# A change to a kernel

A Trainium2 kernel in raw Bass for eight cores. Each change is traced through the code before it is run; then its result is given, and at the end why.

## The inputs

From the reference program:

~~~python
kernel_name = 'mk_decoder_postln_d1_seqx_r4_79f5b9'
~~~

The reference program's inputs, by name, type and shape, before any split over the cores:

~~~text
x: float32 [8, 256, 256]
ctx_1024: float32 [8, 256, 256]
mask_BxSxS2_ik0: int32 [8, 256, 256]
L0_attn_ln_w: float32 [2, 256]
L0_attn_ln_b: float32 [2, 256]
L0_attn_in_proj_w: float32 [2, 1024, 256]
L0_attn_conv_w: float32 [2, 512, 4]
L0_attn_conv_b: float32 [2, 512]
L0_attn_x_proj_w: float32 [2, 48, 512]
L0_attn_dt_proj_w: float32 [2, 512, 16]
L0_attn_dt_proj_b: float32 [2, 512]
L0_attn_A_log: float32 [2, 512, 16]
L0_attn_D_skip: float32 [2, 512]
L0_attn_out_proj_w: float32 [2, 256, 512]
L0_attn_norm_f_w: float32 [256]
L0_attn_norm_f_b: float32 [256]
L0_xattn_w_q: float32 [256, 256]
L0_xattn_w_k: float32 [256, 256]
L0_xattn_w_v: float32 [256, 256]
L0_xattn_w_o: float32 [256, 256]
L0_xattn_b_o: float32 [256]
L0_ffn_w1: float32 [1024, 256]
L0_ffn_conv_w: float32 [1024, 1, 3]
L0_ffn_conv_b: float32 [1024]
L0_ffn_w2: float32 [256, 1024]
~~~

## The kernel

This version passes the check below. Parts that the changes do not touch are left out, as marked.

~~~python
from contextlib import ExitStack
import numpy as np
import concourse.bass as bass
from concourse import mybir
F32 = mybir.dt.float32
BF16 = mybir.dt.bfloat16
I32 = mybir.dt.int32
ALU = mybir.AluOpType
ACT = mybir.ActivationFunctionType
AX = mybir.AxisListType
CORES = 8
P = 128
B, L, D = 8, 256, 256
KD = D // P
LAYERS = 2
E = 2 * D
KE = E // P
# ... lines 18 to 21 left out
W = P
TILES = L // W
VISITS = LAYERS * TILES
PAIRS_N = N // 2
UNITS_N = PAIRS_N * KE // 2
QUARTERS = 4
QUARTER = UNITS_N // QUARTERS
# ... lines 29 to 40 left out
HEADS = 16
DK = D // HEADS
HALF = P // DK
PAIRS = HEADS // 2
# ... lines 45 to 47 left out
H = 4 * D
KH = H // P
# ... lines 50 to 56 left out
W_LNW = W_X_IN + KD * E
# ... lines 58 to 61 left out
W_X = W_Z + KD * E
# ... lines 63 to 202 left out
def decoder_block(nc, ctx, d):
    def sb(name, shape, dt=F32):
        return ctx.enter_context(nc.sbuf_tensor(name, shape, dt))
    def sem(name):
        return ctx.enter_context(nc.semaphore(name))
# ... lines 208 to 211 left out
    dtw = [sb(f"dtw{k}", [R + 1, E]) for k in range(LAYERS)]
# ... lines 213 to 231 left out
    gated = sb("gated", [P, E])
    gT = sb("gT", [P, KE, W])
    xc = [sb(f"xc{k}", [P, KE, W]) for k in range(2)]
    zs = [sb(f"zs{k}", [P, E]) for k in range(2)]
    dt = [sb(f"dt{k}", [P, KE, W]) for k in range(2)]
    dtx = [sb(f"dtx{k}", [P, KE, W]) for k in range(2)]
    dtxT = [sb(f"dtxT{k}", [P, E]) for k in range(2)]
    b_diag = [sb(f"b_diag{k}", [P, HALF_N, W]) for k in range(2)]
    b_rows = [sb(f"b_rows{k}", [P, HALF_N, W]) for k in range(2)]
    c_rows = [sb(f"c_rows{k}", [P, N, W]) for k in range(2)]
    first_decay = sb("first_decay", [P, PAIRS_N, KE, 2])
    carry = sb("carry", [P, PAIRS_N, KE, 2])
    decay = [sb(f"decay{k}", [P, 2, 2, W]) for k in range(DECAYS)]
    state = sb("state", [P, UNITS_N, 2 * 2, W])
    u_sb = [sb(f"u_sb{k}", [P, 2, 2, W]) for k in range(2)]
    weighted = [sb(f"weighted{k}", [P, 2, 2, W]) for k in range(RING)]
    words = lambda a: a[:, :, :].rearrange("p n l -> p (n l)")
    early = words(c_rows[1])
    wk = early[:, 0:KD * D].rearrange("p (k c) -> p k c", k=KD)
    wv = early[:, KD * D:2 * KD * D].rearrange("p (k c) -> p k c", k=KD)
    ctxT = early[:, 2 * KD * D:3 * KD * D].rearrange("p (k l) -> p k l", k=KD)
    mask = early[:, 3 * KD * D:4 * KD * D].bitcast(I32)
    state_words = state[:, :, :, :].rearrange("p s c l -> p (s c l)")
    w = [state_words[:, (2 * k + 1) * W_FFN:(2 * k + 2) * W_FFN] for k in range(2)]
    wq_wo = sb("wq_wo", [P, 2, KD, D])
    rows = sb("rows", [P, 3, D])
    taps = sb("taps", [P, KH, TAPS + 1])
    wq = [sb(f"ffn_wq{k}", [P, W_FFN], BF16) for k in range(2)]
    kx = sb("kx", [P, KD, 2, L])
    parity = sb("parity", [P, 2])
    va = sb("va", [P, TILES, HEADS, DK + 1])
    off = sb("off", [P, TILES, L], BF16)
    keep = sb("keep", [P, TILES])
# ... lines 265 to 270 stand in the diff
    ln_var = sb("ln_var", [P, 4, TILES])
    ln_rstd = sb("ln_rstd", [P, 4, TILES])
    rstd_keep = sb("rstd_keep", [P, TILES])
    negmax = [sb(f"negmax{k}", [P, 2]) for k in range(AHEAD)]
    recip = sb("recip", [P, TILES, HEADS])
    abs_sum = sb("abs_sum", [P, 2])
    w_mean = sb("w_mean", [P, 2])
    w_recip = sb("w_recip", [P, 2])
    amax = sb("amax", [P, 2, TILES])
    scale = sb("scale", [P, 2, TILES])
    factor = sb("factor", [P, 2, TILES])
    by_tile = lambda a: a.rearrange("p (t c) -> p t c", t=TILES)
    probs = [words(c_rows[0])[:, k * 2 * L:(k + 1) * 2 * L].rearrange("p (h l) -> p h l", h=2) for k in range(AHEAD)]
    pT = [sb(f"pT{k}", [P, 2, TILES, P]) for k in range(AHEAD)]
    xf = by_tile(words(b_diag[0])[:, 0:TILES * D])
    xq = by_tile(words(b_diag[0])[:, TILES * D:])
    x1 = by_tile(words(b_rows[0])[:, 0:TILES * D])
    f_out = by_tile(words(b_rows[0])[:, TILES * D:])
    xs = by_tile(words(dt[0]))
    qT = [dtxT[0][:, t * D:(t + 1) * D].rearrange("p (k q) -> p k q", k=KD) for t in range(TILES)]
    o = words(xc[0])[:, 0:D].rearrange("p (h c) -> p h c", h=HEADS)
    oT = xc[0][:, 2:4, :]
    xqT = zs[0][:, 0:D].rearrange("p (k q) -> p k q", k=KD)
    f_xq = by_tile(zs[0][:, D:].bitcast(BF16))
    f_xqT = words(sp_ln)[:, 0:L].bitcast(BF16).rearrange("p (t k q) -> p t k q", t=TILES, k=KD)
    diag = sp_exp[:, 0:TILES, :]
    factor_row = sp_exp[:, TILES:2 * TILES, :]
    y = state_words[:, 0:KH * L].rearrange("p (k l) -> p k l", k=KH)
    at = KH * L
    hidden = state_words[:, at:at + KH * (L + 2)].rearrange("p (k l) -> p k l", k=KH)
    at += KH * (L + 2)
    yq = state_words[:, at:at + KH * L // 2].bitcast(BF16).rearrange("p (k l) -> p k l", k=KH)
    at += KH * L // 2
# ... lines 304 to 308 left out
    y_ps = [ctx.enter_context(nc.psum_tensor(f"y_ps{k}", [P, E], F32)) for k in range(2)]
    u_ps = [ctx.enter_context(nc.psum_tensor(f"u_ps{k}", [P, 2 * 2 * W], F32)) for k in range(2)]
    bank = [ctx.enter_context(nc.psum_tensor(f"bank{k}", [P, E], F32)) for k in range(2)]
# ... lines 312 to 353 left out
    ln_ready = sem("ln_ready")
    small_ready = sem("small_ready")
    square_ready = sem("square_ready")
    sp_sum = sem("sp_sum")
# ... lines 358 to 395 left out
    ln_var_ready = [sem(f"ln_var_ready{k}") for k in range(4)]
    ln_rstd_ready = [sem(f"ln_rstd_ready{k}") for k in range(4)]
# ... lines 398 to 425 left out
    amax_ready = sem("amax_ready")
# ... lines 427 to 439 left out
    hidden_conv_ready = sem("hidden_conv_ready")
    silu_ready = sem("silu_ready")
    fold_step = sem("fold_step")
    amax_ch_ready = sem("amax_ch_ready")
    amaxT_ready = sem("amaxT_ready")
    amax2_ready = sem("amax2_ready")
    scale2_ready = sem("scale2_ready")
    diag2_ready = sem("diag2_ready")
    row2_ready = sem("row2_ready")
    scaled_ready = sem("scaled_ready")
# ... lines 450 to 463 left out
    def gate_bank(v):
        return u_ps if v == VISITS - 1 else bank
    def half_bank(half):
        return bank[1 - half]
    def q_bank(t):
        return u_ps if t else [y_ps[0][:, k * D:(k + 1) * D] for k in range(2)]
# ... lines 470 to 481 left out
    def pair_bank(t, u):
        return ((d_bank + bank + u_ps + d_bank)[u] if t else bank[u % 2])
    def settled(t):
        return slice(t * (P - 1), P - 1 + t * (P + 1))
    with nc.Block() as block:
        @block.sync
        def _(sp):
# ... lines 489 to 495 left out
            for k, half in enumerate(("ffn_w1", "ffn_w2")):
                sp.dma_start(w[k].rearrange("p (k h) -> p k h", k=(KD, KH)[k]),
                             d[half].rearrange("(k p) h -> p k h", p=P)).then_inc(ffn_loaded[k], 16)
            sp.dma_start(skip_diag[0][:, :, :], d["skip_diag"][0]).then_inc(skip_diag_loaded[0], 16)
            sp.dma_start(ctxT, d["ctxT"]).then_inc(ctx_loaded, 16)
            for k, tile_of, loaded in ((1, wk, wk_loaded), (2, wv, wv_loaded)):
                sp.dma_start(tile_of, d["wa"][k].rearrange("(k p) c -> p k c", p=P)).then_inc(loaded, 16)
            sp.dma_start(mask.rearrange("p (t l) -> p t l", t=TILES),
                         d["mask"].rearrange("(t p) c -> p t c", p=P)).then_inc(mask_loaded, 16)
            for v in range(VISITS):
                sp.wait_ge(rows_ready, v + 1)
                sp.dma_start(d["bc_rows"][v], low_rows[XB:XR, :]).then_inc(rows_stored, 16)
                sp.wait_ge(rows_stored, 16 * v + 16)
                after(sp, own_input_ready, UNITS_N // 2 * (v - 1))
                sp.dma_start(b_rows[v % 2][:, :, :],
                             d["bc_rows"][v][HALF_N:N].unsqueeze(0).to_broadcast([P, HALF_N, W])).then_inc(b_rows_loaded, 16)
                after(sp, weigh_done, UNITS_N * (v - 1))
                if v == 1:
                    sp.wait_ge(v_ps_ready, 1)
                    sp.wait_ge(off_ready, 1)
                sp.dma_start(c_rows[v % 2][:, :, :],
                             d["bc_rows"][v][N:2 * N].unsqueeze(0).to_broadcast([P, N, W])).then_inc(c_rows_loaded, 16)
                if v == 0:
                    load_first(1)
                    sp.dma_start(skip_diag[1][:, :, :], d["skip_diag"][1]).then_inc(skip_diag_loaded[1], 16)
                    for k in range(LAYERS):
                        sp.dma_start(w_out[k][:, :, :], d["w_out"][k].rearrange("(k p) c -> p k c", p=P)).then_inc(w_out_loaded[k], 16)
                    sp.dma_start(rows[:, :, :], d["rows"]).then_inc(rows_loaded, 16)
                    sp.dma_start(taps[:, :, :], d["taps"]).then_inc(taps_loaded, 16)
                    for k, place, loaded in ((0, 0, wq_loaded), (3, 1, wo_loaded)):
                        sp.dma_start(wq_wo[:, place], d["wa"][k].rearrange("(k p) c -> p k c", p=P)).then_inc(loaded, 16)
                if v == 1:
                    sp.wait_ge(conv_ready, 2 * TILES)
                    sp.dma_start(conv_diag[:, :, :], d["tap_diag"]).then_inc(tap_diag_loaded, 16)
            for t in range(TILES):
                sp.wait_ge(f_out_ready, t + 1)
                sp.dma_start(d["out"][t * P:(t + 1) * P, :], f_out[:, t, :]).then_inc(out_stored, 16)
# ... lines 533 to 544 stand in the diff
                for e in (2 * half, 2 * half + 1):
                    for k in range(KD):
                        mm = pe.matmul(half_bank(half)[:, e % 2 * W:(e % 2 + 1) * W],
                                       w_in[layer(v)][:, k * E + e * P:k * E + (e + 1) * P], hT[:, k, :],
                                       start=(k == 0), stop=(k == KD - 1))
                mm.then_inc(xin_ready, 1)
            def convolve(v, half):
                if layer(v):
                    pe.wait_ge(tap_diag_loaded, 16)
                else:
                    pe.wait_ge(tap_diag_ready, 2 * half + 2)
                pe.wait_ge(conv_in_ready, 2 * v + half + 1)
                for e in (2 * half, 2 * half + 1):
                    for c in range(CONV):
                        mm = pe.matmul(half_bank(half)[:, e % 2 * W:(e % 2 + 1) * W], conv_diag[:, e * CONV + c, :],
# ... lines 560 to 565 stand in the diff
                after(pe, gated_ready, v - 1)
                if v == 1:
                    pe.wait_ge(k_copied, 1)
                    pe.wait_ge(mean_step, 1)
                for k in range(KD):
                    mm = pe.matmul(y_ps[v % 2][:, :], hT[:, k, :], w_mix[layer(v)][:, W_Z + k * E:W_Z + (k + 1) * E],
                                   start=(k == 0), stop=(k == KD - 1))
                mm.then_inc(z_ready, 1)
            def project_rows(v):
                pe.wait_ge(w_mix_loaded[layer(v)], 32)
                pe.wait_ge(xc_ready, v + 1)
                for e in range(KE):
# ... lines 578 to 583 stand in the diff
                             ident[XB:XB + N, XB:XB + N]).then_inc(rowsT_ready, 1)
            def project_dt(v):
                pe.wait_ge(dt_rows_ready, v + 1)
                for e in range(KE):
# ... lines 588 to 598 stand in the diff
                for e in range(KE):
                    pe.matmul(y_ps[v % 2][:, e * P:(e + 1) * P], xc[v % 2][:, e, :], skip_diag[layer(v)][:, e, :],
                              start=(e == 0), stop=False, skip_group_check=True)
            def unit_input(v, s):
                if not on_pe(s):
                    return
                g = (UNITS_N * v + s) // 2
                if s == 0:
                    pe.wait_ge(dtxT_copied, v + 1)
                    pe.wait_ge(b_diag_ready, v + 1)
                if g == 1:
                    pe.wait_ge(v_ready, 1)
                after(pe, scanned, UNITS_N * v + s - 3)
                for e in range(2):
                    mm = pe.matmul(u_ps[g % 2][:, e * 2 * W:(e + 1) * 2 * W],
                                   dtxT[v % 2][:, (chunk(s) + e) * P:(chunk(s) + e + 1) * P],
                                   b_diag[v % 2][:, 2 * pair(s):2 * pair(s) + 2, :].rearrange("p n l -> p (n l)"),
                                   start=(e == 0), stop=(e == 1 and tile(v) == 0), skip_group_check=True)
                if tile(v):
                    pe.wait_ge(carry_ready, QUARTERS * layer(v) + s // QUARTER + 1)
                    mm = pe.matmul(u_ps[g % 2][:, :].rearrange("p (c l) -> p c l", l=W)[:, :, 0], ident[:, :],
                                   carry[:, pair(s), chunk(s):chunk(s) + 2, :].rearrange("p e n -> p (e n)"),
                                   start=False, stop=True, skip_group_check=True)
                mm.then_inc(input_ready, 1)
            def add_unit(v, s):
                g = UNITS_N * v + s
                pe.wait_ge(weigh_done, g + 1)
                for e in range(2):
                    for n in range(2):
                        mm = pe.matmul(y_ps[v % 2][:, (chunk(s) + e) * P:(chunk(s) + e + 1) * P],
                                       weighted[g % RING][:, e, n, :], ident[:, :], start=False,
# ... lines 630 to 635 stand in the diff
                pe.wait_ge(gated_ready, v + 1)
# ... lines 637 to 642 stand in the diff
                    pe.wait_ge(sp_sum, v + 2)
                pe.wait_ge(gT_ready, v + 1)
                for e in range(KE):
# ... lines 646 to 651 stand in the diff
                pe.matmul(y_ps[1][:, 0:2], ones[:, :], abs_sum[:, :], start=True, stop=True).then_inc(sum_ready, 1)
            def project_keys():
                pe.wait_ge(ctx_loaded, 16)
                pe.wait_ge(wk_loaded, 16)
                for half in range(KD):
                    for k in range(KD):
                        mm = pe.matmul(y_ps[1][:, half * L:(half + 1) * L], wk[:, k, half * P:(half + 1) * P],
                                       ctxT[:, k, :], start=(k == 0), stop=(k == KD - 1))
                mm.then_inc(k_ps_ready, 1)
            def project_values():
                pe.wait_ge(wv_loaded, 16)
                for t in range(TILES):
                    for k in range(KD):
                        mm = pe.matmul(u_ps[1][:, t * D:(t + 1) * D], ctxT[:, k, t * P:(t + 1) * P], wv[:, k, :],
                                       start=(k == 0), stop=(k == KD - 1))
                mm.then_inc(v_ps_ready, 1)
            def turn_q(t):
                pe.wait_ge(gated_ready, VISITS - 1 + t)
                pe.wait_ge(xq_ready, t + 1)
# ... lines 671 to 676 stand in the diff
                for half in range(KD):
                    for k in range(KD):
                        mm = pe.matmul(q_bank(t)[1][:, half * P:(half + 1) * P], wq_wo[:, 0, k, half * P:(half + 1) * P],
                                       xqT[:, k, :], start=(k == 0), stop=(k == KD - 1))
                mm.then_inc(q_ps_ready, 1)
            def scores(t, g):
                first = PAIRS * t + GROUP[t] * g
                if g == 0:
                    pe.wait_ge(q_ready, t + 1)
                    pe.wait_ge(k_copied, 1)
                    pe.wait_ge(off_ready, 1)
                    pe.wait_ge(gT_ready, VISITS - 1 + t)
                    pe.wait_ge(x_added, VISITS - 1 + t)
                    after(pe, scanned, t * UNITS_N * VISITS)
                after(pe, pT_copied, first - 2 if t and g else first)
                pairs = range(GROUP[t] * g, GROUP[t] * (g + 1))
                for u in pairs:
                    half, r = u // (PAIRS // 2), u % (PAIRS // 2) * 2 * DK
                    pe.matmul(pair_bank(t, u)[:, :], qT[t][r:r + 2 * DK, half, :],
                              kx[r:r + 2 * DK, half, :, :].rearrange("p h l -> p (h l)"), start=True, stop=False)
                for u in pairs:
                    pe.matmul(pair_bank(t, u)[:, :].rearrange("p (h l) -> p h l", h=2), masked[:, :],
                              off[:, t:t + 1, :].to_broadcast([P, 2, L]), start=False, stop=True).then_inc(scores_ready, 1)
            def turn_probs(t, u):
                i = PAIRS * t + u
                pe.wait_ge(exp_done, i + 1)
                for h in range(2):
                    for k in range(TILES):
                        mm = pe.transpose(pair_bank(t, u)[:, (h * TILES + k) * P:(h * TILES + k + 1) * P],
                                          probs[i % AHEAD][:, h, k * P:(k + 1) * P], ident[:, :])
                mm.then_inc(pT_ready, 1)
            def weigh_values(t, u):
                i = PAIRS * t + u
                pe.wait_ge(pT_copied, i + 1)
                for h in range(2):
                    head = 2 * u + h
                    for k in range(TILES):
# ... lines 714 to 732 stand in the diff
                turned = y_ps[t][:, 0:P].bitcast(BF16)
# ... lines 734 to 739 stand in the diff
                after(pe, hidden_ready, 2 * t + half)
                for h in range(KH // 2):
                    e = half * KH // 2 + h
                    for k in range(KD):
# ... lines 744 to 759 stand in the diff
                        mm = pe.matmul(u_ps[t][:, 0:D], yq[:, e, t * P:(t + 1) * P], wq[1][:, e * D:(e + 1) * D],
# ... lines 761 to 766 stand in the diff
                     "project_out": project_out, "mean_weights": mean_weights, "project_keys": project_keys,
                     "project_values": project_values, "turn_q": turn_q, "project_q": project_q, "scores": scores,
                     "turn_probs": turn_probs, "weigh_values": weigh_values, "turn_o": turn_o, "project_o": project_o,
                     "turn_tokens": turn_tokens, "linear_1": linear_1, "turn_largest": turn_largest,
                     "scale_rows": scale_rows, "linear_2": linear_2}
            for what, *where in ORDER:
                if what in parts:
                    parts[what](*where)
        @block.scalar
        def _(act):
            act.preload_act_table_set(EXP_LN)
            act.wait_ge(consts_ready, 1)
            def negative_A(k):
                act.wait_ge(w_mix_loaded[k], 32)
                nc.scalar.activation(negA[k][:, :, :],
                                     w_mix[k][:, W_ALOG:W_MIX_ALL].rearrange("p (k n) -> p k n", k=KE),
                                     ACT.Exp).then_inc(expA_ready, 1)
                act.wait_ge(expA_ready, k + 1)
                nc.scalar.activation(negA[k][:, :, :], negA[k][:, :, :], ACT.Copy, scale=-1.0).then_inc(negA_ready, 1)
            def copy_hT(v):
                if tile(v) == 0:
                    act.wait_ge(w_in_loaded[layer(v)], 16)
                after(act, z_ready, v)
                act.wait_ge(xnT_ready, v + 1)
                for k in range(KD):
                    a = nc.scalar.activation(hT[:, k, :], bank[0][:, k * W:(k + 1) * W], ACT.Identity,
                                             bias=ln_vec(v, W_LNB, k), scale=ln_vec(v, W_LNW, k))
                a.then_inc(hT_ready, 1)
            def copy_x(v, half):
                act.wait_ge(xin_ready, 2 * v + half + 1)
                nc.scalar.activation(conv_in[layer(v)][:, 2 * half:2 * half + 2, PAD + tile(v) * W:PAD + (tile(v) + 1) * W],
                                     half_bank(half)[:, 0:2 * W].rearrange("p (e l) -> p e l", e=2),
# ... lines 799 to 806 left out
            def silu_z(v):
                act.wait_ge(z_ready, v + 1)
                nc.scalar.activation(zs[v % 2][:, :], y_ps[v % 2][:, :], ACT.Silu).then_inc(zs_ready, 1)
                act.preload_act_table_set(EXP_LN)
            def copy_rows(v):
                after(act, rows_stored, 16 * v)
                act.wait_ge(proj_ready, v + 1)
                nc.scalar.activation(low_rows[0:R, :], bank[0][0:R, 0:W], ACT.Copy).then_inc(dt_rows_ready, 1)
                nc.scalar.activation(low_rows[XB:XR, :], bank[0][XB:XR, 0:W], ACT.Copy).then_inc(rows_ready, 1)
            def exponentials(v):
                act.wait_ge(dtraw_ready, v + 1)
                nc.scalar.activation(sp_exp[:, :, :], bank[1][:, :].rearrange("p (e l) -> p e l", e=KE),
# ... lines 819 to 822 left out
                nc.scalar.activation(sp_ln[:, :, :], sp_exp[:, :, :], ACT.Ln, bias=1.0).then_inc(ln_ready, 1)
            def square(v):
                act.wait_ge(b_diag_ready, v + 1)
                act.wait_ge(small_ready, v + 1)
                nc.scalar.activation(bank[0][:, :], dtx[v % 2][:, :, :].rearrange("p e l -> p (e l)"), ACT.Square,
                                     bias=series_bias[:, 0:1], scale=SERIES_SCALE).then_inc(square_ready, 1)
            def relus(v):
                act.wait_ge(dtraw_ready, v + 1)
                nc.scalar.activation(bank[1][:, :], bank[1][:, :], ACT.Relu).then_inc(relu_ready, 1)
# ... lines 832 to 836 left out
            def copy_dtxT(v):
                act.wait_ge(dtxT_ready, v + 1)
                nc.scalar.activation(dtxT[v % 2][:, :], bank[0][:, :], ACT.Copy).then_inc(dtxT_copied, 1)
# ... lines 840 to 843 left out
            def unit_decay(v, s):
                g = UNITS_N * v + s
# ... lines 846 to 861 left out
            def copy_keys():
                act.wait_ge(k_ps_ready, 1)
                act.wait_ge(parity_ready, 1)
                for h in range(2):
                    a = nc.scalar.activation(kx[:, :, h, :], y_ps[1][:, :].rearrange("p (k l) -> p k l", k=KD),
                                             ACT.Copy, scale=parity[:, h:h + 1])
                a.then_inc(k_copied, 1)
            def copy_values():
                act.wait_ge(v_ps_ready, 1)
                nc.scalar.activation(va[:, :, :, 0:DK], u_ps[1][:, :].rearrange("p (k h c) -> p k h c", k=TILES, h=HEADS),
# ... lines 872 to 881 left out
            def exps(t, u):
                i = PAIRS * t + u
# ... lines 884 to 889 left out
            def copy_probs(t, u):
                i = PAIRS * t + u
# ... lines 892 to 895 left out
            def copy_oT(t):
                after(act, o_proj_ready, t)
                act.wait_ge(oT_ready, t + 1)
                nc.scalar.activation(oT, y_ps[t][:, 0:D].rearrange("p (k q) -> p k q", k=KD), ACT.Copy).then_inc(oT_copied, 1)
            def copy_tokens(t):
                act.wait_ge(f_xqT_ready, t + 1)
                nc.scalar.activation(f_xqT[:, t, :, :], y_ps[t][:, 0:P].bitcast(BF16).rearrange("p (k q) -> p k q", k=KD),
                                     ACT.Copy).then_inc(f_xqT_copied, 1)
                nc.scalar.activation(factor_row[:, t, :], y_ps[t][:, P:2 * P], ACT.Copy).then_inc(factor_row_ready, 1)
# ... lines 905 to 911 left out
            def silu_hidden(t):
                if t == 0:
                    act.preload_act_table_set(SILU)
                for half in range(2):
                    act.wait_ge(hidden_conv_ready, KH * t + KH // 2 * (half + 1))
                    part = y[:, half * KH // 2:(half + 1) * KH // 2, settled(t)]
                    nc.scalar.activation(part, part, ACT.Silu).then_inc(silu_ready, 1)
# ... lines 919 to 929 left out
        def _(ve):
# ... lines 931 to 940 left out
            def b_diagonals(v):
                after(ve, input_ready, UNITS_N // 2 * (v - 1))
                ve.wait_ge(rowsT_ready, v + 1)
                nc.vector.tensor_tensor(b_diag[v % 2][:, :, :], ident[:, :].unsqueeze(1).to_broadcast([P, HALF_N, P]),
                                        bank[0][:, W:W + HALF_N].unsqueeze(2).to_broadcast([P, HALF_N, P]),
# ... lines 946 to 949 left out
            def series(v):
                flat = lambda a: a[:, :, :].rearrange("p e l -> p (e l)")
                ve.wait_ge(ln_ready, v + 1)
                ve.wait_ge(relu_ready, v + 1)
                nc.vector.scalar_tensor_tensor(out=flat(dt[v % 2]), in0=flat(sp_ln), scalar=LN_SMALL,
                                               in1=bank[1][:, :], op0=ALU.max, op1=ALU.add).then_inc(sp_sum, 1)
                ve.wait_ge(square_ready, v + 1)
                nc.vector.scalar_tensor_tensor(out=bank[0][:, :], in0=bank[0][:, :], scalar=SERIES_ADD,
                                               in1=flat(dtx[v % 2]), op0=ALU.add, op1=ALU.mult).then_inc(series_ready, 1)
                ve.wait_ge(sp_sum, v + 1)
                ve.wait_ge(series_ready, v + 1)
                nc.vector.scalar_tensor_tensor(out=flat(dt[v % 2]), in0=flat(dt[v % 2]), scalar=LN_SMALL,
                                               in1=bank[0][:, :], op0=ALU.subtract, op1=ALU.add).then_inc(dt_ready, 1)
# ... lines 963 to 966 left out
            def scan(v, s):
                g = UNITS_N * v + s
                if g == UNITS_N // 2:
                    ve.wait_ge(wq_ready, 2)
                after(ve, weigh_done, g - UNITS_N + 1)
                if on_pe(s):
                    ve.wait_ge(input_ready, g // 2 + 1)
                    u = u_ps[g // 2 % 2][:, :]
                else:
                    if tile(v):
                        ve.wait_ge(carry_added, UNITS_N // 2 * layer(v) + s // 2 + 1)
# ... lines 978 to 984 left out
            def gate(v):
                ve.wait_ge(y_added, UNITS_N * (v + 1))
                ve.wait_ge(zs_ready, v + 1)
                after(ve, gatedT_ready, v)
                nc.vector.tensor_tensor(gated[:, :], y_ps[v % 2][:, :], zs[v % 2][:, :], ALU.mult).then_inc(gated_ready, 1)
# ... lines 990 to 997 left out
            def mean_weights():
                ve.wait_ge(sum_ready, 1)
                nc.vector.tensor_scalar(w_mean[:, :], y_ps[1][:, 0:2], 1.0 / (H * D), TINY, ALU.mult,
# ... lines 1001 to 1021 left out
            def moments(k, t, source):
# ... lines 1023 to 1026 left out
                nc.vector.tensor_scalar(ln_var[:, k, t:t + 1], ln_mean[:, k, t, 1:2], EPS, None,
                                        ALU.add).then_inc(ln_var_ready[k], 1)
            def normed(k, t, out, source, rstds):
                return nc.vector.tensor_scalar(out, source, ln_mean[:, k, t, 0:1], rstds[:, t:t + 1], ALU.subtract, ALU.mult)
            def statistics_f(t):
                ve.wait_ge(x_added, VISITS - 1 + t)
# ... lines 1033 to 1038 left out
            def norm_f_add(t):
                ve.wait_ge(ln_rstd_ready[0], t + 1)
# ... lines 1041 to 1047 left out
            def norm_1(t):
                ve.wait_ge(ln_rstd_ready[1], t + 1)
# ... lines 1050 to 1055 left out
            def maximum(t, u):
                i = PAIRS * t + u
# ... lines 1058 to 1061 left out
            def normalise_o(t):
                sums = y_ps[t][:, 0:HEADS * (DK + 1)].rearrange("p (h c) -> p h c", h=HEADS)
                ve.wait_ge(pv_done, PAIRS * (t + 1))
# ... lines 1065 to 1067 left out
                nc.vector.tensor_tensor(o, sums[:, :, 0:DK], recip[:, t, :].unsqueeze(2).to_broadcast([P, HEADS, DK]),
                                        ALU.mult).then_inc(o_ready, 1)
            def add_o(t):
                ve.wait_ge(x1b_ready, t + 1)
                ve.wait_ge(o_proj_ready, t + 1)
                nc.vector.tensor_tensor(x1[:, t, :], y_ps[t][:, D:], x1[:, t, :], ALU.add).then_inc(x2_added, 1)
                ve.wait_ge(x2_added, t + 1)
                moments(2, t, x1[:, t, :])
            def norm_2(t):
                ve.wait_ge(ln_rstd_ready[2], t + 1)
# ... lines 1078 to 1084 left out
            def quantise(t):
                ve.wait_ge(x2_ready, t + 1)
                nc.vector.tensor_reduce(amax[:, 0, t:t + 1], x1[:, t, :], AX.X, ALU.max,
                                        apply_absolute_value=True).then_inc(amax_ready, 1)
                ve.wait_ge(amax_ready, t + 1)
# ... lines 1090 to 1097 left out
            def unscale(t, half):
                if t == 0 and half == 0:
                    ve.wait_ge(weigh_done, UNITS_N * VISITS)
# ... lines 1101 to 1103 left out
                ve.wait_ge(h_ready, 2 * t + half + 1)
                nc.vector.tensor_tensor(hidden[:, half * KH // 2:(half + 1) * KH // 2, 1 + t * P:1 + (t + 1) * P],
                                        y_ps[t][:, :].rearrange("p (h l) -> p h l", h=KH // 2),
                                        factor_row[:, t:t + 1, :].to_broadcast([P, KH // 2, P]),
                                        ALU.mult).then_inc(hidden_ready, 1)
            def outer_taps(t, c):
# ... lines 1110 to 1112 left out
                for e in (2 * c, 2 * c + 1):
                    ve.wait_ge(tap_mid, KH * t + e + 1)
                    nc.vector.scalar_tensor_tensor(out=y[:, e, at], in0=hidden[:, e, at], scalar=taps[:, e, 0:1],
                                                   in1=y[:, e, at], op0=ALU.mult, op1=ALU.add).then_inc(tap_low, 1)
                for e in (2 * c, 2 * c + 1):
                    ve.wait_ge(tap_low, KH * t + e + 1)
                    nc.vector.scalar_tensor_tensor(out=y[:, e, at], in0=hidden[:, e, at.start + 2:at.stop + 2],
                                                   scalar=taps[:, e, 2:3], in1=y[:, e, at], op0=ALU.mult,
                                                   op1=ALU.add).then_inc(hidden_conv_ready, 1)
            def largest(t, half):
                at = settled(t)
                n = at.stop - at.start
                ve.wait_ge(silu_ready, 2 * t + half + 1)
                nc.vector.tensor_reduce(fold[:, half, 0:n], y[:, half * KH // 2:(half + 1) * KH // 2, at].rearrange("p k l -> p l k"),
                                        AX.X, ALU.max, apply_absolute_value=True).then_inc(fold_step, 1)
                if half:
                    ve.wait_ge(fold_step, 2 * t + 2)
                    nc.vector.tensor_tensor(amax_ch[:, at], fold[:, 0, 0:n], fold[:, 1, 0:n], ALU.max).then_inc(amax_ch_ready, 1)
            def scale_hidden():
                ve.wait_ge(amaxT_ready, 1)
                nc.vector.tensor_reduce(amax[:, 1, :], bank[0][:, 0:L].rearrange("p (t q) -> p t q", t=TILES), AX.X,
                                        ALU.max).then_inc(amax2_ready, 1)
                ve.wait_ge(amax2_ready, 1)
                token_scales(1, 0, TILES, token_step[1], 0).then_inc(scale2_ready, 1)
                ve.wait_ge(scale2_ready, 1)
                nc.vector.tensor_tensor(diag2, ident[:, :].unsqueeze(1).to_broadcast([P, TILES, P]),
                                        scale[:, 1, :].unsqueeze(2).to_broadcast([P, TILES, P]),
                                        ALU.mult).then_inc(diag2_ready, 1)
            def quantise_hidden(c):
                ve.wait_ge(row2_ready, 1)
                nc.vector.tensor_tensor(y[:, 2 * c:2 * c + 2, :], y[:, 2 * c:2 * c + 2, :],
                                        bank[1][:, 0:L].unsqueeze(1).to_broadcast([P, 2, L]), ALU.mult).then_inc(scaled_ready, 1)
                ve.wait_ge(scaled_ready, c + 1)
                nc.vector.tensor_scalar(yq[:, 2 * c:2 * c + 2, :], y[:, 2 * c:2 * c + 2, :], MAGIC, MAGIC, ALU.add,
                                        ALU.subtract).then_inc(yq_ready, 1)
            def add_ffn(t):
                ve.wait_ge(y_ready, KH // 2)
                nc.vector.scalar_tensor_tensor(out=xs[:, t, :], in0=u_ps[t][:, 0:D], scalar=factor[:, 1, t:t + 1],
                                               in1=x1[:, t, :], op0=ALU.mult, op1=ALU.add).then_inc(x3_ready, 1)
                ve.wait_ge(x3_ready, t + 1)
                moments(3, t, xs[:, t, :])
            def last_norm(t):
                ve.wait_ge(ln_rstd_ready[3], t + 1)
                normed(3, t, f_out[:, t, :], xs[:, t, :], ln_rstd[:, 3, :]).then_inc(f_out_ready, 1)
            for k in range(DECAYS):
                zeroed = nc.vector.memset(d_ps[k][:, :, :, 0:1], 0.0)
            zeroed.then_inc(edges_zeroed, 1)
            ve.wait_ge(consts_ready, 1)
            nc.vector.tensor_reduce(parity[:, :], head_rows[:, :].rearrange("p (r h) -> p h r", h=2), AX.X,
                                    ALU.add).then_inc(parity_ready, 1)
            parts = {"statistics": statistics, "b_diagonals": b_diagonals, "smaller": smaller,
                     "series": series, "scale_x": scale_x, "scan": scan, "gate": gate, "add_out": add_out,
                     "sum_weights": sum_weights, "mean_weights": mean_weights, "quantise_weights": quantise_weights,
                     "mask_off": mask_off, "statistics_f": statistics_f, "norm_f": norm_f, "norm_f_add": norm_f_add,
                     "statistics_1": statistics_1, "norm_1": norm_1, "maximum": maximum, "normalise_o": normalise_o,
                     "add_o": add_o, "norm_2": norm_2, "quantise": quantise, "unscale": unscale,
                     "outer_taps": outer_taps, "largest": largest, "scale_hidden": scale_hidden,
                     "quantise_hidden": quantise_hidden, "add_ffn": add_ffn, "last_norm": last_norm}
            for what, *where in ORDER:
                if what in parts:
                    parts[what](*where)
        @block.gpsimd
        def _(pool):
            nc.gpsimd.memset(ident[:, :], 0.0)
            nc.gpsimd.memset(minus_half[:, :], -0.5)
            nc.gpsimd.memset(series_bias[:, :], SERIES_BIAS)
            for k in range(DECAYS):
                nc.gpsimd.memset(decay[k][:, :, :, 0:1], 0.0)
            for k in range(LAYERS):
                nc.gpsimd.memset(conv_in[k][:, :, 0:PAD], 0.0)
# ... lines 1183 to 1188 stand in the diff
            pool.wait_ge(consts_step, 1)
            for diagonal, value in ((ident, 1.0), (ident_b, 1.0), (masked, MASKED)):
                nc.gpsimd.affine_select(out=diagonal[:, :], in_=diagonal[:, :], compare_op=ALU.not_equal, fill=value,
                                        base=0, pattern=[[-1, P]], channel_multiplier=1)
            nc.gpsimd.affine_select(out=head_rows[:, :], in_=head_rows[:, :], compare_op=ALU.is_ge, fill=0.0, base=0,
                                    pattern=[[-DK, HALF]], channel_multiplier=1).then_inc(consts_step, 1)
            pool.wait_ge(consts_step, 2)
            nc.gpsimd.affine_select(out=head_rows[:, :], in_=head_rows[:, :], compare_op=ALU.is_ge, fill=0.0,
                                    base=DK - 1, pattern=[[DK, HALF]], channel_multiplier=-1).then_inc(consts_step, 1)
            pool.wait_ge(consts_step, 3)
            nc.gpsimd.drain().then_inc(consts_ready, 1)
            def root(v):
                pool.wait_ge(var_ready, v + 1)
                after(pool, xn_ready, v)
                nc.gpsimd.tensor_tensor(rstd[:, :], var_eps[:, :], minus_half[:, :], ALU.pow).then_inc(root_ready, 1)
                pool.wait_ge(root_ready, v + 1)
                pool.wait_ge(mean_ready, v + 1)
                nc.gpsimd.tensor_tensor(shift[:, :], minus_mean[:, :], rstd[:, :], ALU.mult).then_inc(rstd_ready, 1)
            def tap_diagonals(k, e):
                pool.wait_ge(w_in_loaded[k], 16)
                nc.gpsimd.tensor_tensor(
                    conv_diag[:, e * CONV:(e + 1) * CONV, :], ident[:, :].unsqueeze(1).to_broadcast([P, CONV, P]),
                    w_in[k][:, W_CW + e * CONV:W_CW + (e + 1) * CONV].unsqueeze(2).to_broadcast([P, CONV, P]),
                    ALU.mult).then_inc(tap_diag_ready, 1)
            def first_exponents(v):
                pool.wait_ge(negA_ready, layer(v) + 1)
                pool.wait_ge(dt_ready, v + 1)
                nc.gpsimd.tensor_tensor(first_decay[:, :, :, :].rearrange("p j e n -> p e j n"),
                                        negA[layer(v)][:, :, :].rearrange("p e (j n) -> p e j n", n=2),
                                        dt[v % 2][:, :, 0:1].unsqueeze(3).to_broadcast([P, KE, PAIRS_N, 2]),
                                        ALU.mult).then_inc(first_dtA_ready, 1)
            def carry_over(v, q):
                pool.wait_ge(first_decay_ready, layer(v) + 1)
                pool.wait_ge(scanned, UNITS_N * (v - 1) + (q + 1) * QUARTER)
# ... lines 1223 to 1226 left out
            def unit_input(v, s):
                if on_pe(s):
                    return
                g = (UNITS_N * v + s) // 2
# ... lines 1231 to 1233 left out
                after(pool, scanned, UNITS_N * v + s - 3)
                j = 2 * (pair(s) - PAIRS_N // 2)
                nc.gpsimd.tensor_tensor(u_sb[g % 2][:, :, :, :],
                                        dtx[v % 2][:, chunk(s):chunk(s) + 2, :].unsqueeze(2).to_broadcast([P, 2, 2, W]),
                                        b_rows[v % 2][:, j:j + 2, :].unsqueeze(1).to_broadcast([P, 2, 2, W]),
                                        ALU.mult).then_inc(own_input_ready, 1)
            def add_carry(v, s):
                if on_pe(s) or not tile(v):
                    return
                g = (UNITS_N * v + s) // 2
# ... lines 1244 to 1247 left out
            def weigh(v, s):
                g = UNITS_N * v + s
# ... lines 1250 to 1253 left out
                nc.gpsimd.tensor_tensor(weighted[g % RING][:, :, :, :],
                                        state[:, slot(s), :, :].rearrange("p (e n) l -> p e n l", e=2),
                                        c_rows[v % 2][:, 2 * pair(s):2 * pair(s) + 2, :].unsqueeze(1).to_broadcast([P, 2, 2, W]),
# ... lines 1257 to 1261 left out
            def roots(k, t):
                pool.wait_ge(ln_var_ready[k], t + 1)
                nc.gpsimd.tensor_tensor(ln_rstd[:, k, t:t + 1], ln_var[:, k, t:t + 1], minus_half[:, :],
                                        ALU.pow).then_inc(ln_rstd_ready[k], 1)
# ... lines 1266 to 1284 left out
def lay_out(v):
# ... lines 1286 to 1289 left out
    xp = np.concatenate([xp[:, :, :R], np.zeros((LAYERS, E, XB - R), np.float32), xp[:, :, R:]], axis=2)
    in_proj = f[m + "in_proj_w"].transpose(0, 2, 1)
    w_in = np.concatenate([rows(in_proj[:, :, :E], KD), rows(f[m + "ln_w"], KD), rows(f[m + "ln_b"], KD),
                           rows(f[m + "conv_w"], KE)], axis=2)
    w_mix = np.concatenate([
        rows(in_proj[:, :, E:], KD), rows(xp, KE), rows(f[m + "conv_b"], KE),
# ... lines 1296 to 1301 left out
    shared = {
# ... lines 1303 to 1311 left out
        "taps": np.concatenate([f["L0_ffn_conv_w"].reshape(KH, P, TAPS), f["L0_ffn_conv_b"].reshape(KH, P, 1)],
# ... lines 1313 to 1321 left out
def kernel(**inputs):
# ... lines 1323 to 1328 left out
    d["bc_rows"] = nc.dram_tensor("bc_rows_dram", (VISITS, 2 * N, W), F32, kind="Internal").ap()
# ... lines 1330 to 1335 left out
~~~

## The check

Each version is built for the chip and then run in the instruction-level simulator with its race detector on. The run must end, and the outputs must be finite and agree with the reference within bounds. A version can fail by a data race, a semaphore race, a deadlock, NaN or inf, wrong values, a read of memory that it has not written, or a refusal by the build. The simulator fills memory that was never written with NaN and refuses most reads of bytes that still belong to an earlier tile.

## Change 1, to the kernel above

~~~diff
--- before.py
+++ after.py
@@ -265,6 +265,7 @@
     masked = sb("masked", [P, P], BF16)
     head_rows = sb("head_rows", [P, HALF])
     ident_b = sb("ident_b", [P, P], BF16)
+    zero_b = sb("zero_b", [P, P], BF16)
     ones = sb("ones", [P, P])
     ln_stats = sb("ln_stats", [P, 4, TILES, 6])
     ln_mean = sb("ln_mean", [P, 4, TILES, 2])
@@ -533,12 +534,22 @@
             sp.wait_ge(out_stored, 16 * TILES)
         @block.tensor
         def _(pe):
+            four = ident_b[:, :].unsqueeze(1).to_broadcast([P, E // P, P])
+            def keep_clock(free, times):
+                for _ in range(times):
+                    pe.matmul(free[:, :], ident_b[:, :], four, start=True, stop=True)
+            def add_zeros(into, columns, times):
+                for _ in range(times):
+                    pe.matmul(into[:, 0:columns], zero_b[:, :], four[:, 0:columns // P, :], start=False, stop=False,
+                              skip_group_check=True)
             def turn_x(v):
                 after(pe, dtxT_copied, v)
                 pe.wait_ge(xn_ready, v + 1)
                 for k in range(KD):
                     mm = pe.transpose(bank[0][:, k * W:(k + 1) * W], xn[:, k * P:(k + 1) * P], ident[:, :])
                 mm.then_inc(xnT_ready, 1)
+                if v == 0:
+                    keep_clock(y_ps[1], 4)
             def project_x(v, half):
                 after(pe, sp_sum, v)
                 pe.wait_ge(hT_ready, v + 1)
@@ -560,6 +571,8 @@
                                        conv_in[layer(v)][:, e, tile(v) * W + c:tile(v) * W + c + W],
                                        start=(c == 0), stop=(c == CONV - 1))
                 mm.then_inc(conv_ready, 1)
+                if v == 0 and half:
+                    keep_clock(y_ps[1], 6)
             def project_z(v):
                 pe.wait_ge(w_mix_loaded[layer(v)], 32)
                 pe.wait_ge(hT_ready, v + 1)
@@ -578,6 +591,8 @@
                     mm = pe.matmul(bank[0][0:XR, 0:W], w_mix[layer(v)][:, W_X + e * XR:W_X + (e + 1) * XR],
                               xc[v % 2][:, e, :], start=(e == 0), stop=(e == KE - 1))
                 mm.then_inc(proj_ready, 1)
+                if v == 0:
+                    keep_clock(y_ps[1], 2)
             def turn_rows(v):
                 pe.wait_ge(rows_ready, v + 1)
                 pe.transpose(bank[0][:, W:W + N], low_rows[XB:XB + N, :],
@@ -588,11 +603,20 @@
                     mm = pe.matmul(bank[1][:, e * W:(e + 1) * W], dtw[layer(v)][:, e * P:(e + 1) * P], low_rows[0:R + 1, :],
                                    start=True, stop=True)
                 mm.then_inc(dtraw_ready, 1)
+                if v == 0:
+                    keep_clock(u_ps[0], 5)
             def turn_dtx(v):
+                if v == 0:
+                    pe.wait_ge(ln_ready, 1)
+                    keep_clock(u_ps[0], 4)
+                    pe.wait_ge(sp_sum, 1)
+                    keep_clock(u_ps[0], 4)
                 pe.wait_ge(dtx_ready, v + 1)
                 for e in range(KE):
                     mm = pe.transpose(bank[0][:, e * P:(e + 1) * P], dtx[v % 2][:, e, :], ident[:, :])
                 mm.then_inc(dtxT_ready, 1)
+                if v == 0:
+                    keep_clock(u_ps[0], 3)
             def skip(v):
                 pe.wait_ge(skip_diag_loaded[layer(v)], 16)
                 pe.wait_ge(zs_ready, v + 1)
@@ -630,6 +654,8 @@
                                        stop=(pair(s) == PAIRS_N - 1 and n == 1), is_transpose=True,
                                        skip_group_check=True)
                 mm.then_inc(y_added, 1)
+                if v + 1 < VISITS and UNITS_N - 4 <= s < UNITS_N - 1:
+                    add_zeros(y_ps[v % 2], E, 2)
             def turn_gated(v):
                 if v + 1 < VISITS:
                     pe.wait_ge(dtxT_copied, v + 2)
@@ -637,6 +663,8 @@
                 for e in range(KE):
                     mm = pe.transpose(gate_bank(v)[0][:, e * W:(e + 1) * W], gated[:, e * P:(e + 1) * P], ident[:, :])
                 mm.then_inc(gatedT_ready, 1)
+                if v + 1 < VISITS:
+                    keep_clock(y_ps[v % 2], 2)
             def project_out(v):
                 pe.wait_ge(w_out_loaded[layer(v)], 16)
                 if v + 1 < VISITS:
@@ -646,6 +674,8 @@
                     mm = pe.matmul(gate_bank(v)[1][:, 0:D], gT[:, e, :], w_out[layer(v)][:, e, :], start=(e == 0),
                                    stop=(e == KE - 1))
                 mm.then_inc(out_ready, 1)
+                if v + 1 < VISITS:
+                    keep_clock(y_ps[v % 2], 3)
             def mean_weights():
                 pe.wait_ge(w_abs_ready, 2)
                 pe.wait_ge(k_copied, 1)
@@ -671,6 +701,8 @@
                 for k in range(KD):
                     mm = pe.transpose(q_bank(t)[0][:, k * P:(k + 1) * P], xq[:, t, k * P:(k + 1) * P], ident[:, :])
                 mm.then_inc(xqT_ready, 1)
+                if t:
+                    keep_clock(y_ps[1], 2)
             def project_q(t):
                 pe.wait_ge(wq_loaded, 16)
                 pe.wait_ge(xqT_copied, t + 1)
@@ -714,19 +746,36 @@
                         mm = pe.matmul(y_ps[t][:, head * (DK + 1):(head + 1) * (DK + 1)], pT[i % AHEAD][:, h, k, :],
                                        va[:, k, head, :], start=(k == 0), stop=(k == TILES - 1))
                 mm.then_inc(pv_done, 1)
+                if t == 0 and 2 <= u < PAIRS - 2:
+                    keep_clock(y_ps[1], 2)
+                if t and PAIRS - 5 <= u < PAIRS - 1:
+                    add_zeros(y_ps[1], P, 5)
+                if t and u == PAIRS - 1:
+                    keep_clock(u_ps[0], 3)
             def turn_o(t):
                 pe.wait_ge(o_ready, t + 1)
                 for k in range(KD):
                     mm = pe.transpose(y_ps[t][:, k * P:(k + 1) * P],
                                       o[:, k * HALF:(k + 1) * HALF, :].rearrange("p h c -> p (h c)"), ident[:, :])
                 mm.then_inc(oT_ready, 1)
+                if t:
+                    keep_clock(u_ps[0], 2)
             def project_o(t):
                 pe.wait_ge(wo_loaded, 16)
                 pe.wait_ge(oT_copied, t + 1)
                 for k in range(KD):
                     mm = pe.matmul(y_ps[t][:, D:], oT[:, k, :], wq_wo[:, 1, k, :], start=(k == 0), stop=(k == KD - 1))
                 mm.then_inc(o_proj_ready, 1)
+                if t:
+                    keep_clock(u_ps[0], 3)
             def turn_tokens(t):
+                if t:
+                    pe.wait_ge(ln_var_ready[2], 2)
+                    keep_clock(u_ps[0], 2)
+                    pe.wait_ge(ln_rstd_ready[2], 2)
+                    keep_clock(u_ps[0], 2)
+                    pe.wait_ge(amax_ready, 2)
+                    keep_clock(u_ps[0], 2)
                 pe.wait_ge(factor_diag_ready, t + 1)
                 pe.matmul(y_ps[t][:, P:2 * P], ones[:, :], diag[:, t, :], start=True, stop=True)
                 pe.wait_ge(f_xq_ready, t + 1)
@@ -734,6 +783,8 @@
                 for k in range(KD):
                     mm = pe.transpose(turned[:, k * P:(k + 1) * P], f_xq[:, t, k * P:(k + 1) * P], ident_b[:, :])
                 mm.then_inc(f_xqT_ready, 1)
+                if t:
+                    keep_clock(u_ps[0], 2)
             def linear_1(t, half):
                 pe.wait_ge(f_xqT_copied, t + 1)
                 pe.wait_ge(factor_row_ready, t + 1)
@@ -744,16 +795,32 @@
                         mm = pe.matmul(y_ps[t][:, h * P:(h + 1) * P], wq[0][:, k * H + e * P:k * H + (e + 1) * P],
                                        f_xqT[:, t, k, :], start=(k == 0), stop=(k == KD - 1))
                 mm.then_inc(h_ready, 1)
+                if t:
+                    keep_clock(u_ps[0], 2)
             def turn_largest():
+                for settled_units in range(KH + 1, 2 * KH + 1):
+                    pe.wait_ge(hidden_conv_ready, settled_units)
+                    keep_clock(u_ps[0], 2)
+                pe.wait_ge(silu_ready, 2 * TILES)
+                keep_clock(u_ps[0], 3)
+                pe.wait_ge(fold_step, 2 * TILES)
+                keep_clock(u_ps[0], 2)
                 pe.wait_ge(amax_ch_ready, TILES)
                 for t in range(TILES):
                     mm = pe.transpose(bank[0][:, t * P:(t + 1) * P], amax_ch[:, t * P:(t + 1) * P], ident[:, :])
                 mm.then_inc(amaxT_ready, 1)
             def scale_rows():
+                pe.wait_ge(amax2_ready, 1)
+                keep_clock(bank[0], 2)
+                pe.wait_ge(scale2_ready, 1)
+                keep_clock(bank[0], 2)
                 pe.wait_ge(diag2_ready, 1)
                 pe.matmul(bank[1][:, 0:L], ones[:, :], diag2.rearrange("p t q -> p (t q)"), start=True,
                           stop=True).then_inc(row2_ready, 1)
+                keep_clock(bank[0], 2)
             def linear_2(c):
+                pe.wait_ge(scaled_ready, c + 1)
+                keep_clock(bank[0], 1)
                 pe.wait_ge(yq_ready, c + 1)
                 for t in range(TILES):
                     for e in (2 * c, 2 * c + 1):
@@ -761,6 +828,7 @@
                                        start=(e == 0), stop=(e == KH - 1))
                 mm.then_inc(y_ready, 1)
             pe.wait_ge(consts_ready, 1)
+            keep_clock(y_ps[1], 6)
             parts = {"turn_x": turn_x, "project_x": project_x, "convolve": convolve, "project_z": project_z,
                      "project_rows": project_rows, "turn_rows": turn_rows, "project_dt": project_dt, "turn_dtx": turn_dtx, "skip": skip,
                      "unit_input": unit_input, "add_unit": add_unit, "turn_gated": turn_gated,
@@ -1183,6 +1251,7 @@
             nc.gpsimd.memset(ones[:, :], 1.0)
             nc.gpsimd.memset(low_rows[0:XB, :], 1.0)
             nc.gpsimd.memset(ident_b[:, :], 0.0)
+            nc.gpsimd.memset(zero_b[:, :], 0.0)
             nc.gpsimd.memset(masked[:, :], 0.0)
             nc.gpsimd.memset(va[:, :, :, DK:DK + 1], 1.0)
             nc.gpsimd.memset(head_rows[:, :], 1.0).then_inc(consts_step, 1)
~~~

### Trace

1. The hunks in order.
- `zero_b`, a new bf16 [P, P] tile in SBUF.
- `keep_clock` writes 512 columns of a PSUM bank with `start=True`. `add_zeros` multiplies by `zero_b` with `start=False`.
- `turn_x`, `convolve`, `project_rows` (v = 0): y_ps[1].
- `project_dt`, `turn_dtx` (v = 0): u_ps[0], with waits on `ln_ready` and `sp_sum`.
- `add_unit`: zeros into y_ps[v%2].
- `turn_gated`, `project_out`: y_ps[v%2] for v < 3.
- `turn_q(1)`: y_ps[1].
- `weigh_values`: y_ps[1] for t = 0, zeros into y_ps[1][:, 0:128] for t = 1, then u_ps[0].
- `turn_o`, `project_o`, `turn_tokens`, `linear_1` (t = 1), `turn_largest`: u_ps[0], some behind new waits.
- `scale_rows`, `linear_2`: bank[0].
- Six warm-up matmuls into y_ps[1] at the start, and a Pool memset of `zero_b`.

2. Are the operands legal and written? `four` is `ident_b` broadcast over E // P = 4, so [128, 4, 128], 512 moving columns and one 2 KiB fp32 bank. Both operands are bf16 and the output is fp32 PSUM. The memset of `zero_b` stands before `head_rows`'s `.then_inc(consts_step, 1)`, and a Pool drain precedes `consts_ready`. PE waits `pe.wait_ge(consts_ready, 1)` before any of this. `zero_b` costs 256 bytes per partition. Closed.

3. Do the first trips disturb visit 0? The warm-up and the v = 0 calls overwrite y_ps[1], while visit 0 gathers z and y in y_ps[0]. `project_keys` also uses y_ps[1]; its place in ORDER is in left-out lines. The u_ps[0] calls of `project_dt(0)` and `turn_dtx(0)` precede `unit_input(0, 0)`, which needs `dtxT_copied` at 1 and therefore `dtxT_ready`. The three matmuls after `dtxT_ready` are ahead of it on the PE queue, and it starts with `start=(e == 0)`. The printed lines show no conflict.

4. Does `add_zeros` in `add_unit` erase y? `skip` has `start=(e == 0), stop=False`: block 0 clears the whole bank's bits, blocks 0 to 3 then each set their columns, 512 in all. No printed later matmul of this accumulation has `start=True`; `add_unit` has `start=False`. At s = UNITS_N-4 to UNITS_N-2 every bit is set, so +0 is added. `gate` waits `y_added` for UNITS_N * (v + 1), reached only by the last unit, behind these matmuls on PE. That use is sound.

5. Do the y_ps[v%2] overwrites after `turn_gated` and `project_out` meet a reader? Before them PE executes `pe.wait_ge(gated_ready, v + 1)`, and that increment comes from the DVE instruction that reads y_ps[v%2]. For v = 2, tile 0's `turn_q` needs `xq_ready`, which hangs on the output just projected. Before `project_z(v + 2)` refills the bank, PE order decides; ORDER is not printed.

6. What of y_ps[1] in `weigh_values(0, u)`, u = 2 to 5? Tile 0 accumulates in y_ps[0]; y_ps[1] belongs to visit 3 until `gate(3)`. `turn_q(0)` waits for `gated_ready` 3 and `xq_ready` 1, and `scores(0, g)` has no `scanned` bound, so an overlap with visit 3 is possible if ORDER interleaves them. Should one of these calls fall between `skip(3)` and `gate(3)`, it would replace y. ORDER is left out, so this stays undecided.

7. Now the zeros for tile 1: `if t and PAIRS - 5 <= u < PAIRS - 1: add_zeros(y_ps[1], P, 5)`, with PAIRS = 8, so u = 3, 4, 5, 6. DK = 256 / 16 = 16, so a head owns 17 columns. After u = 3 heads 0 to 7 cover columns 0 to 135. All 128 target columns have data, but are their bits set? The accumulation is not opened once: every head runs `start=(k == 0), stop=(k == TILES - 1)`.

8. By hand at u = 3. Head 6, k = 0, clears the bank's bits and sets 102 to 118; k = 1 adds. Head 7, k = 0, clears the whole bank's bits again, then sets 119 to 135; k = 1 adds. Columns 0 to 118 keep data but have clear bits. The Trainium skill (PSUM page) gives `first_mm`'s zero region as the whole 2 KiB bank on the written quadrants, whichever bytes the matmul writes, and says a later matmul without it overwrites where the bit is clear. The first zero matmul therefore writes 0.0 over columns 0 to 118 and adds 0 to 119 to 127. The other four change nothing.

9. At u = 4, head 9's `start=True` clears the bits once more, and the zeros take 119 to 127 as well. u = 5 and 6 repeat this. Nothing later rewrites heads 0 to 6, as u = 7 writes heads 14 and 15, columns 238 to 271. Could the simulator clear only the named columns? The passing `skip` opens blocks 1 to 3 with `start=False` in a bank that z's matmuls filled earlier. It needs the clear from block 0 to reach them, so bank-wide clearing is already relied upon.

10. What reads the damage? Column DK of each head holds the denominator, because `va[:, :, :, DK:DK + 1]` is 1.0. For heads 0 to 6 these are columns 16, 33, up to 118, now all 0. `normalise_o(1)` waits for `pv_done` at 16, reached after u = 7. It then multiplies `sums[:, :, 0:DK]` by `recip[:, t, :]`. The lines filling `recip` are left out; by name and use it is the reciprocal of the sums. A reciprocal of 0 is inf, and 0 times inf is NaN. `turn_o`, `project_o` and `add_o` carry this into x1 of tile 1, and then into the output.

11. Remaining places. `keep_clock(u_ps[0], 3)` at u = 7 follows `pT_copied` 16, so pair 4's bank has been read. The new `turn_tokens` waits ask for statistics that follow `project_o(1)`, already issued. `turn_largest` waits for 9 to 16 of `hidden_conv_ready`, raised by DVE after `linear_1(1, 1)`. `scale_rows` uses bank[0] after `amax2_ready`, its reader. `linear_2(c)` waits for `scaled_ready` c + 1, needing only `row2_ready`. No deadlock is visible there.

12. Weighing. The y_ps[1] filler of tile 0 is only possible trouble. The zeroing of heads 0 to 6 in tile 1 follows from PE's program order on every schedule. The zeroed denominators make non-finite values the expected form, ahead of merely wrong finite ones; an unseen guard on `recip` would turn it into wrong values.

Verdict before the run: it produces NaN or inf (chance of passing: 10 in 100).

### Result

The version produced NaN or inf.

~~~text
NonfiniteError: recip has 14336 nonfinite elements, 43.75%
~~~

## Trying a fix

Steps 7 to 10 found it: `add_zeros(y_ps[1], P, 5)` zeroes seven denominators of tile 1, so `recip` turns nonfinite. 14336 is 14 per partition over eight cores, twice those seven; the printed lines do not derive the rest. The filler needs a bank holding no finished heads.

~~~diff
--- before.py
+++ after.py
@@ -750,5 +750,5 @@
                     keep_clock(y_ps[1], 2)
                 if t and PAIRS - 5 <= u < PAIRS - 1:
-                    add_zeros(y_ps[1], P, 5)
+                    keep_clock(bank[0], 5)
                 if t and u == PAIRS - 1:
                     keep_clock(u_ps[0], 3)
~~~

For u = 3 to 6 PE has waited for `pT_copied` at 12 or more, while pair 2, the user of `bank[0]` in tile 1, is copied at 11. No printed use of `bank[0]` follows before `turn_largest`, and with the filler off `y_ps[1]` the heads there stay whole. The risks are a left-out reader of `bank[0]`, and the tile 0 filler in `y_ps[1]`, which could replace visit 3's y under an unseen ORDER and give wrong values. Chance of passing: 66 in 100.

The patched version passed the check.

The run confirms that moving this filler off `y_ps[1]` removes the nonfinite values; the patched version was not run on a chip. The patch cures the fault, keeps five filler matmuls at each u. It also changes their kind: each now writes 512 columns with `start=True` instead of adding zeros to 128. "14 per partition over eight cores" misreads the message: likely it counts `recip[:, t, :]` broadcast to [128, 16, 16], where 7 × 128 × 16 = 14336 of 32768, leaving no rest.

## Why change 1 failed

The deciding rule is the Trainium skill's PSUM page: `first_mm` clears the written-bits of a whole 2 KiB bank on the written quadrants, and a later matmul without it overwrites where the bit is clear. A chip would therefore lose the sums too. Before the change no such matmul touched finished heads: each head's `start=False` matmul wrote only the columns that its own start had just set.

The trace in hindsight. The forecast of NaN or inf was right. Steps 7 to 9 decided it and hold; step 10 carried the loss to `recip`.

Step 10 rested on left-out lines for the filling of `recip`, and step 12 left open a guard on it. The message settles the latter: nonfinite values reach `recip`.

Steps 3, 5 and 6 left overlaps to the unprinted ORDER. The patched version still has those fillers, including `keep_clock(y_ps[1], 2)` for t = 0. Its pass clears them for the simulator.

To carry over. When a zero matmul with `start=False` is slipped into a PSUM bank as filler, check how many groups with `start=True` share that bank. After each such start, the zero matmul overwrites every column it names on the cleared quadrants that no matmul has written since, and does not add to it.
